# A change to a kernel

A Trainium2 kernel in raw Bass. Each change is traced through the code before it is run; then its result is given, and at the end why.

## The kernel

This version passes the check below. Parts that the changes do not touch are left out, as marked.

~~~python
from contextlib import ExitStack
import concourse.bass as bass
# ... lines 3 to 8 stand in the diff
AX = mybir.AxisListType
LN_EXP = "natural_log_exp_and_others"
P = 128
D = 512
DC = D // P
B = 8
L = 128
TOK = B * L
HALF = TOK // 2
HB = B // 2
H = 4
INTER = 1792
NM = INTER // P
E = 4
RANK = 8
EPS = 1e-5
FUTURE = 1e30
CH = 1024
N_IN = 11
N_CONV = 6
IN_CHUNKS = (N_IN + 1) // 2
# ... lines 30 to 36 stand in the diff
    + tuple((m, hf) for m in range(4, N_IN) for hf in range(2))
CONV_ORDER = tuple((m, hf) for m, hf in IN_ORDER if 1 <= m <= N_CONV)
N_TAPS = 4
DT_LO = 32
N_CONST = 7
# ... lines 42 to 48 stand in the diff
    with es:
        def sb(name, shape, dt=F32):
# ... lines 51 to 69 stand in the diff
        xT = big[:, 8192:9216]
        bT = big[:, 9216:10240]
        dI = big[:, 10240:10752].rearrange("p (h q) -> p h q", h=H)
# ... lines 73 to 78 left out
        hid = big[:, :].rearrange("p (t n) -> p t n", t=B)
        hn = tmp[:, 0:1024].rearrange("p (b n) -> p b n", b=2)
# ... lines 81 to 89 left out
        x2T = tmp[:, 2560:3072]
# ... lines 91 to 121 left out
        bank = [es.enter_context(nc.psum_tensor(f"bank{i}", [P, D], F32)) for i in range(8)]
# ... lines 123 to 125 left out
        raw_in = [sem(f"raw_in{i}") for i in range(RAW)]
# ... lines 127 to 130 left out
        vec_setup = sem("vec_setup")
        idle_ok = sem("idle_ok")
        expa_ok = sem("expa_ok")
# ... lines 134 to 140 stand in the diff
        sp_rest, sp_sum, sp_abs, sp_relu, sp_exp, sp_ln = sem("sp_rest"), sem("sp_sum"), sem("sp_abs"), sem("sp_relu"), sem("sp_exp"), sem("sp_ln")
        dt_ok, a_ok, cs_ok = sem("dt_ok"), sem("a_ok"), sem("cs_ok")
        cv_init, cv_tap, cv_done = sem("cv_init"), sem("cv_tap"), sem("cv_done")
        s1_done, xb_ok, dec_exp = sem("s1_done"), sem("xb_ok"), sem("dec_exp")
        att_ok, attd_ok, y_ps, y_gated = sem("att_ok"), sem("attd_ok"), sem("y_ps"), sem("y_gated")
        y_hi, y_lo = sem("y_hi"), sem("y_lo")
        op_done, h_ok, hx_ok = sem("op_done"), sem("h_ok"), sem("hx_ok")
# ... lines 148 to 153 stand in the diff
            [sem(f"ln{i}_{what}") for i in (1, 2, 3)] for what in ("u", "st", "mv", "log", "rs", "out"))
        q_ps, q_ok, sc_ps, mx_ok, ex_ok = sem("q_ps"), sem("q_ok"), sem("sc_ps"), sem("mx_ok"), sem("ex_ok")
        rinv_ok, exT_ps, exT_ok, pv_ps = sem("rinv_ok"), sem("exT_ps"), sem("exT_ok"), sem("pv_ps")
        x2_ps, x2_ok, x2_hi, x2_lo = sem("x2_ps"), sem("x2_ok"), sem("x2_hi"), sem("x2_lo")
        route_ps, lg_step, z_step, zm_ok = sem("route_ps"), sem("lg_step"), sem("z_step"), sem("zm_ok")
        zmT_ps, zmT_ok, ffn_ps = sem("zmT_ps"), sem("zmT_ok"), sem("ffn_ps")
        block = es.enter_context(nc.Block())
        def tok(b):
# ... lines 162 to 167 stand in the diff
            return ap.rearrange("p (c q) -> p c q", c=DC)
        def context(t):
            return (big[:, bass.ds(t * (NM * P), D)], big[:, bass.ds(t * (NM * P) + D, D)])
        @block.sync
        def _(sp):
            def load_chunk(n):
                sp.dma_start(raw[:, raw_slot(n), :], wstream[n]).then_inc(raw_in[raw_slot(n)], 16)
# ... lines 175 to 186 left out
            load_chunk(2)
            for dst, src in ((dsk[:, :], d_skip.partition_broadcast(P)),
                             (ln2r, ln2_w.partition_broadcast(P)), (ga[:, :, :], gate_lora),
# ... lines 190 to 210 stand in the diff
                    sp.wait_ge(ctx_in[t % 2], 32 * (t // 2))
                keyT, key = context(t)
                sp.dma_start(keyT, ctxT[t]).then_inc(ctx_in[t % 2], 16)
# ... lines 214 to 216 left out
        def _(pool):
# ... lines 218 to 232 left out
            def lo_part(n, dst, hi):
                pool.wait_ge(w_hi, n + 1)
                pool.tensor_tensor(dst, raw[:, raw_slot(n), :], hi.bitcast(F32), ALU.subtract).then_inc(w_lo, 1)
# ... lines 236 to 262 left out
            def residual(b):
                pool.wait_ge(h_ok, b + 1)
                pool.tensor_tensor(rows[:, b, :], rows[:, b, :], acc[:, b % 2, :], ALU.add).then_inc(hx_ok, 1)
# ... lines 266 to 272 stand in the diff
                if b >= 1:
                    residual(b - 1)
# ... lines 275 to 285 stand in the diff
            return IN_ORDER.index(CONV_ORDER[i])
# ... lines 287 to 289 left out
        def three_pass(pe, ps, a_hi, a_lo, b_hi, b_lo, first, last):
            pe.matmul(ps, a_hi, b_lo, start=first, stop=False)
            pe.matmul(ps, a_hi, b_hi, start=False, stop=False)
            return pe.matmul(ps, a_lo, b_hi, start=False, stop=last)
        @block.tensor
        def _(pe):
# ... lines 296 to 365 left out
            def out_proj(b):
# ... lines 367 to 369 left out
                pe.wait_ge(y_lo, b + 1)
                if b >= 2:
# ... lines 372 to 384 stand in the diff
            def gate_up(par, hf, parts=(0, 1)):
                for g in parts:
                    for c in range(DC):
# ... lines 388 to 394 stand in the diff
                for _ in range(count):
                    pe.matmul(bank[bk][:, :], weights, values, start=True, stop=True)
# ... lines 397 to 423 left out
            for b in range(B + 1):
# ... lines 425 to 428 left out
                if b == B - 1:
                    pe.wait_ge(w_lo, LOOP_CHUNK)
                    pe.wait_ge(h2_lo, HB)
                    gate_up(0, 0, (0,))
# ... lines 433 to 468 stand in the diff
                pe.wait_ge(ln_out[0], t + 1)
                for c in range(DC):
                    mm = pe.transpose(bank[2][:, bass.ts(c, P)], u1[:, bass.ts(c, P)], ident[:, :])
                mm.then_inc(q_ps, 1)
            def attend(t, par):
                pe.wait_ge(q_ok, t + 1)
                pe.wait_ge(ctx_in[par], 16 * (t + 2 - par))
                keyT, _ = context(t)
                for c in range(DC):
                    mm = pe.matmul(bank[4][:, 0:P], qT[:, bass.ts(c, P)], blocks(keyT)[:, c, :],
# ... lines 479 to 487 left out
            def turn_x2(t, par):
                pe.wait_ge(ln_out[1], t + 1)
                for c in range(DC):
                    mm = pe.transpose(bank[3][:, bass.ts(c, P)], u2[:, par, bass.ts(c, P)], ident[:, :])
                mm.then_inc(x2_ps, 1)
            def route(t, bk=7):
                pe.wait_ge(x2_ok, t + 1)
                for c in range(DC):
                    mm = pe.matmul(bank[bk][:, 0:E + E * RANK], x2T[:, bass.ts(c, P)], ga[:, c, :],
                                   start=(c == 0), stop=(c == DC - 1))
                mm.then_inc(route_ps, 1)
# ... lines 499 to 511 stand in the diff
                pe.transpose(bank[7][:, P:2 * P], zm, ident[:, :]).then_inc(zmT_ps, 1)
            def lora(t, bk=6):
                pe.wait_ge(zmT_ok, t + 1)
                pe.matmul(bank[bk][:, :], zmT[:, :], lbS[:, :], start=False, stop=True).then_inc(ffn_ps, 1)
            def tail(t, par, d=True, a=True, f=True, first_d=False, first_f=False):
# ... lines 517 to 537 left out
                if d:
# ... lines 539 to 545 stand in the diff
            tail(2, 0, first_f=True)
            with pe.Fori(1, B // 2 - 1) as j:
# ... lines 548 to 568 left out
            route(last - 1)
# ... lines 570 to 576 stand in the diff
            base(last, bk=0)
            turn_z(last)
            lora(last, bk=0)
# ... lines 580 to 587 stand in the diff
                    act.wait_ge(ip_done, last_of_chunk(n - 2) + 1)
                hi_part(n, ringS[:, n % 2, 0, :])
# ... lines 590 to 639 left out
            def decay(b):
# ... lines 641 to 645 left out
                for h in range(H):
                    act.activation(dec[:, b % 2, h, :], bank[b % 2][:, bass.ts(h, L)], ACT.Exp,
# ... lines 648 to 661 stand in the diff
                act.wait_ge(raw_in[raw_slot(0)], 16)
                act.activation(ringS[:, 0, 0, q_], raw[:, raw_slot(0), q_], ACT.Copy).then_inc(w0_hi, 1)
# ... lines 664 to 707 left out
            decay(1)
# ... lines 709 to 721 stand in the diff
                    norm2(b - 1)
                if b == 3:
# ... lines 724 to 757 stand in the diff
                act.activation(hidS[:, par, 0, :], big[:, bass.ds(t * (NM * P), NM * P)], ACT.Copy) \
                    .then_inc(hid_hi, 1)
# ... lines 760 to 783 left out
            def tail(t, par, a=True, f=True, g=True, split=True, first_split=False):
# ... lines 785 to 799 left out
                    copy_z(t - 2)
# ... lines 801 to 808 stand in the diff
# ... lines 809 to 834 left out
        def _(v):
# ... lines 836 to 845 left out
            def low(t, src, hi_ready, done):
                v.wait_ge(hi_ready, t + 1)
                v.tensor_tensor(token_cols(t, 1), blocks(src), token_cols(t, 0).bitcast(F32),
                                ALU.subtract).then_inc(done, 1)
# ... lines 850 to 922 left out
            def gate_y(b):
                v.wait_ge(y_ps, b + 1)
                if b == 0:
# ... lines 926 to 931 stand in the diff
                    v.wait_ge(h2_ps, b - 1)
                v.tensor_tensor(acc[:, b % 2, :], bank[2 + b % 2][:, :], rows[:, b, :], ALU.add).then_inc(h_ok, 1)
            def norm2(b):
                v.wait_ge(rs2, b + 1)
                v.wait_ge(hx_ok, b + 1)
                v.scalar_tensor_tensor(out=acc[:, b % 2, :], in0=acc[:, b % 2, :], scalar=rst[:, 1, b:b + 1],
                                       in1=ln2r, op0=ALU.mult, op1=ALU.mult).then_inc(hn2, 1)
            att(0)
            att(1)
# ... lines 941 to 982 stand in the diff
                                hidS[:, par, 0, :].bitcast(F32), ALU.subtract).then_inc(hid_lo, 1)
# ... lines 984 to 1020 left out
            def add_ffn(t, par, u=u3, bk=6, stored_tiles=None):
                v.wait_ge(ffn_ps, t + 1)
                if stored_tiles is not None:
                    v.wait_ge(stored, 16 * stored_tiles)
# ... lines 1025 to 1034 stand in the diff
            def add_attention(t, par):
# ... lines 1036 to 1041 left out
            def tail(t, par, a=True, f=True, g=True, split=True, first_g=False):
# ... lines 1043 to 1060 left out
                if a:
                    add_attention(t - 1, 1 - par)
                    moments(1, t - 1, u2[:, 1 - par, :])
# ... lines 1064 to 1069 stand in the diff
            tail(4, 0)
            with v.Fori(2, B // 2 - 1) as j:
# ... lines 1072 to 1127 left out
    wstream = np.concatenate([w_in, w_out, ring[0:2], np.stack(loop)])
# ... lines 1129 to 1145 left out
        args.append(nc.dram_tensor(name, a.shape, F32, kind="ExternalInput").ap())
# ... lines 1147 to 1150 left out
~~~

## The check

Each version is built for the chip and then run in the instruction-level simulator with its race detector on. The run must end, and the outputs must be finite and agree with the reference within bounds. A version can fail by a data race, a semaphore race, a deadlock, NaN or inf, wrong values, a read of memory that it has not written, or a refusal by the build. The simulator fills memory that was never written with NaN and refuses most reads of bytes that still belong to an earlier tile. The race detector takes semaphore waits and drains, with what follows from them, as order. Queue order serves between TensorE's matmuls and transposes, except in the row-tile case below; on another engine it does not order a compute instruction's write after an earlier compute instruction's read, whatever the distance. It also counts as data races, when nothing orders them, two engines on one PSUM bank and 32-partition quadrant, reads included; two matmuls from different row tiles of one tiling mode into one bank and quadrant; and two Pool instructions in which different Q7 cores both read or both write the same 16 partitions, the cores being counted from each operand's start partition. A wait on an engine's compute instruction covers its earlier compute instructions. Most reads of SBUF or PSUM bytes last written under another tensor's name are refused, padding included.

## Change 1, to the kernel above

~~~diff
--- before.py
+++ after.py
@@ -3,6 +3,7 @@
 from concourse import mybir
 F32 = mybir.dt.float32
 F32R = mybir.dt.float32r
+U8 = mybir.dt.uint8
 BF16 = mybir.dt.bfloat16
 ALU = mybir.AluOpType
 ACT = mybir.ActivationFunctionType
@@ -30,7 +31,23 @@
 OUT_CHUNK = IN_CHUNKS
 GU_CHUNK = OUT_CHUNK + 2
 LOOP_CHUNK = GU_CHUNK + 2
-RAW = 3
+RAW = 4
+N_GROUP = NM
+G0 = 2
+HALF_K = DC // 2 * P
+B11, B21, B22, T1, T2, T3, T4 = range(7)
+A11, A12, A22, S1, S2, S3, S4 = range(7)
+PRODUCTS = ((A11, B11), (S2, T2), (S1, T1), (S3, T3), (S4, B22), (A22, T4), (A12, B21))
+P1, P6, P5, P7, P3, P4, P2 = range(7)
+WD_SET = tuple(moving for _, moving in PRODUCTS)
+RING = (0, 1, 4, 5, 2, 3, 6, 7)
+GATE_ORDER = (3, 1, 2, 0)
+POOL_WD = (0, 2, 4)
+MOVING_AT = 0
+STATION_AT = MOVING_AT + 7 * 2 * CH
+SIDE_AT = STATION_AT + 7 * CH
+RAW_AT = SIDE_AT + 4 * CH
+ARENA = RAW_AT + RAW * CH
 SEGS = ((0, 8), (8, 10), (10, 12), (12, 14))
 END_SEGS = ((0, 8), (8, 9), (9, 10), (10, 11), (11, 14))
 IN_ORDER = tuple((m, hf) for hf in range(2) for m in range(4)) \
@@ -42,7 +59,15 @@
 def last_of_chunk(n):
     return max(i for i, (m, hf) in enumerate(IN_ORDER) if m // 2 == n)
 def raw_slot(n):
-    return (n - LOOP_CHUNK) % RAW
+    return n % RAW
+def group_load(g):
+    return LOOP_CHUNK - G0 + g
+def wd_load(i):
+    return group_load(N_GROUP) + i
+def base_load(i):
+    return wd_load(NM // 2) + i
+def landed(n):
+    return 16 * (n // RAW + 1)
 def build(nc, x, ctx, ctxT, wstream, conv_w, conv_b, a_log, d_skip, dt_bias, ln1_w, ln2_w,
           gate_lora, expert_bias, lora_b, out):
     es = ExitStack()
@@ -51,19 +76,36 @@
             return es.enter_context(nc.sbuf_tensor(name, shape, dt))
         def sem(name):
             return es.enter_context(nc.semaphore(name))
-        cols_t = sb("cols", [P, 2 * 2 * DC * HALF], F32R)
-        cols = cols_t[:, :].rearrange("p (b s n) -> p b s n", b=2, s=2)
-        colsT = cols_t[:, :].rearrange("p (b s c t) -> p b s c t", b=2, s=2, c=DC)
-        hidS = cols[:, :, :, 0:NM * P]
-        x2S = cols[:, :, :, NM * P:NM * P + 2 * P]
-        wdS_t = sb("wdS", [P, 2 * NM * D], F32R)
-        wdS = wdS_t[:, :].rearrange("p (s n) -> p s n", s=2)
-        ringS_t = sb("ringS", [P, 2 * 2 * CH], F32R)
-        ringS = ringS_t[:, :].rearrange("p (b s n) -> p b s n", b=2, s=2)
+        arena = -(-nc.sbuf_base // 32) * 32
+        sb("arena", [P, 4 * ARENA], U8)
+        def at(name, word, shape, dt=F32):
+            return nc.alloc_sbuf_tensor_at(name, shape, dt, offset=arena + 4 * word)
+        moving_t = at("moving", MOVING_AT, [P, 7 * 2 * CH], F32R)
+        movingS = moving_t[:, :].rearrange("p (m s c n) -> p m s c n", m=7, s=2, c=2)
+        wdS = moving_t[:, :].rearrange("p (m s n) -> p m s n", m=7, s=2)
+        colsT = moving_t[:, 0:2 * 2 * DC * HALF].rearrange("p (b s c t) -> p b s c t", b=2, s=2, c=DC)
+        station_t = at("station", STATION_AT, [P, 2 * 2 * NM * P], F32R)
+        groupS = station_t[:, :].rearrange("p (b s n) -> p b s n", b=2, s=2)
+        hidS = groupS
+        yS = station_t[:, 0:3 * CH].rearrange("p (b s n) -> p b s n", b=3, s=2)
+        ringS = station_t[:, 3 * CH:7 * CH].rearrange("p (b s n) -> p b s n", b=2, s=2)
+        side_t = at("side", SIDE_AT, [P, 4 * CH], F32R)
+        sideS = side_t[:, :].rearrange("p (s n) -> p s n", s=2)
+        side = at("side_f32", SIDE_AT, [P, 4 * CH])
+        raw = at("raw", RAW_AT, [P, RAW, CH])
+        rawS = at("rawS", RAW_AT, [P, RAW * CH], F32R)
+        b12S = rawS[:, 0:2 * CH].rearrange("p (s c n) -> p s c n", s=2, c=2)
+        x2S = rawS[:, CH:2 * CH].rearrange("p (s n) -> p s n", s=2)
         rows = sb("rows", [P, B, D])
         big = sb("big", [P, NM * TOK])
-        raw = sb("raw", [P, RAW, CH])
         tmp = sb("tmp", [P, 7 * D])
+        sums = side[:, 0:CH]
+        sg = tmp[:, 0:4 * D].rearrange("p (k n) -> p k n", k=4)
+        part1 = (tmp[:, 4 * D:5 * D], tmp[:, 5 * D:6 * D])
+        u2u3 = (tmp[:, 6 * D:7 * D], side[:, 4 * D:5 * D])
+        u4 = (side[:, 5 * D:6 * D], side[:, 6 * D:7 * D])
+        c22 = (side[:, 2 * D:3 * D], side[:, 3 * D:4 * D])
+        tf = (tmp[:, 4 * D:6 * D], tmp[:, 4 * D:6 * D], side[:, 2 * D:4 * D], tmp[:, 4 * D:6 * D])
         szT = big[:, 0:4096].rearrange("p (h t) -> p h t", h=H)
         lb = big[0:3 * E * RANK, 0:D]
         cT = big[:, 4096:8192].rearrange("p (h t) -> p h t", h=H)
@@ -134,7 +176,6 @@
         w_hi = sem("w_hi")
         w0_hi, w0_lo, dt_lo = sem("w0_hi"), sem("w0_lo"), sem("dt_lo")
         w_lo = sem("w_lo")
-        ring_lo = sem("ring_lo")
         sq1, lr1, rs1, hn1 = sem("sq1"), sem("lr1"), sem("rs1"), sem("hn1")
         hT_ps, hT_hi, hT_lo = sem("hT_ps"), sem("hT_hi"), sem("hT_lo")
         ip_done, z_done = sem("ip_done"), sem("z_done")
@@ -148,6 +189,15 @@
         sq2, lr2, rs2, hn2 = sem("sq2"), sem("lr2"), sem("rs2"), sem("hn2")
         h2_ps, h2_hi, h2_lo = sem("h2_ps"), sem("h2_hi"), sem("h2_lo")
         gu_done, sg_ok, hid_ok = sem("gu_done"), sem("sg_ok"), sem("hid_ok")
+        t_step, t_diff, t3_ok, t_f32, t_hi, t_lo = sem("t_step"), sem("t_diff"), sem("t3_ok"), sem("t_f32"), sem("t_hi"), sem("t_lo")
+        g_sum, g_hi, g_lo = sem("g_sum"), sem("g_hi"), sem("g_lo")
+        st_done, st_p1, st_u2, st_u4, st_u3 = sem("st_done"), sem("st_p1"), sem("st_u2"), sem("st_u4"), sem("st_u3")
+        st_c22, st_c12, st_c21, st_c11 = sem("st_c22"), sem("st_c12"), sem("st_c21"), sem("st_c11")
+        consumed = (st_p1, st_u2, st_c22, st_u3, st_c12, st_c21, st_c11)
+        gate_ok, up11_ok, up_ok = sem("gate_ok"), sem("up11_ok"), sem("up_ok")
+        wd_hi, wd_lo, wd_lo2 = sem("wd_hi"), sem("wd_lo"), sem("wd_lo2")
+        bw_hi, bw_lo = sem("bw_hi"), sem("bw_lo")
+        hid0_hi, hid0_lo = sem("hid0_hi"), sem("hid0_lo")
         lb_ok = sem("lb_ok")
         hid_hi, hid_lo, down_ps = sem("hid_hi"), sem("hid_lo"), sem("down_ps")
         ln_u, ln_st, ln_mv, ln_log, ln_rs, ln_out = (
@@ -162,6 +212,30 @@
             return bass.ts(b, L)
         def token_cols(t, part):
             return colsT[:, t // HB, part, :, bass.ts(t % HB, P)]
+        def h2_cols(t, part):
+            q = bass.ts(t % HB, P)
+            if t < HB:
+                return (movingS[:, B11:B21 + 1, part, :, q],)
+            return (b12S[:, part, :, q], movingS[:, B22, part, :, q])
+        def h2_src(t, bk):
+            src = bank[bk][:, :].rearrange("p (g c q) -> p g c q", g=2, c=2)
+            return (src,) if t < HB else (src[:, 0, :, :], src[:, 1, :, :])
+        def h2_bank(t):
+            return 4 if t <= HB else t
+        def classic(hf, part, c):
+            if hf == 0:
+                return movingS[:, (B11, B21)[c // 2], part, c % 2, :]
+            return b12S[:, part, c, :] if c < 2 else movingS[:, B22, part, c - 2, :]
+        def t_f32_of(t):
+            return tf[t - HB].rearrange("p (m c q) -> p m c q", m=4, c=2)
+        def t_cols(t, part):
+            return movingS[:, T1:T4 + 1, part, :, bass.ts(t - HB, P)]
+        def hid_block(m, hf):
+            return hid[:, HB * hf:HB * (hf + 1), bass.ts(m, P)]
+        def product_bank(g, n):
+            return bank[RING[(7 * (g - G0) + n) % 8]][:, :]
+        def wd(part, k):
+            return wdS[:, WD_SET[k // 2], part, bass.ts(k % 2, D)]
         def half(hf):
             return bass.ts(hf, HALF)
         def blocks(ap):
@@ -190,21 +264,42 @@
                              *((lb[bass.ts(i, E * RANK), :], lora_b) for i in range(3)),
                              (eb[:, :], expert_bias.partition_broadcast(P))):
                 sp.dma_start(dst, src).then_inc(const_in, 16)
+            load_chunk(3)
             for n in range(RAW, LOOP_CHUNK):
                 sp.wait_ge(w_lo, n - RAW + 1)
                 load_chunk(n)
-            for i in range(RAW):
-                sp.wait_ge(w_lo, LOOP_CHUNK + i - RAW + 1)
-                load_chunk(LOOP_CHUNK + i)
-            with sp.Fori(1, NM // 2) as j:
-                chunks = [sp.snap(3 * j + (LOOP_CHUNK + i)) for i in range(RAW)]
-                for i in range(RAW):
-                    if i == 0:
-                        sp.wait_ge(w_lo, j + LOOP_CHUNK)
-                    else:
-                        sp.wait_ge(ring_lo, 2 * j + (i - 2))
-                    sp.dma_start(raw[:, i, :], wstream[bass.ds(chunks[i], 1)]
-                                 .rearrange("a p n -> (a p) n")).then_inc(raw_in[i], 16)
+            for g in range(G0, N_GROUP):
+                n = group_load(g)
+                if n - RAW < LOOP_CHUNK - 2:
+                    sp.wait_ge(w_lo, n - RAW + 1)
+                elif n - RAW < LOOP_CHUNK:
+                    sp.wait_ge(gu_done, 4)
+                    sp.wait_ge(t3_ok, HB)
+                else:
+                    sp.wait_ge(g_sum, 4 * (g - RAW - G0 + 1))
+                    sp.wait_ge(g_lo, 4 * (g - RAW - G0) + 2)
+                first = LOOP_CHUNK + 3 * (g // 2 - 1) + 1
+                sp.dma_start(raw[:, raw_slot(n), :].rearrange("p (a n) -> p a n", a=2),
+                             wstream[first:first + 2, :, bass.ts(g % 2, D)].rearrange("a p n -> p a n")) \
+                    .then_inc(raw_in[raw_slot(n)], 16)
+            def wait_wd_lo(sp, j):
+                if j in POOL_WD:
+                    sp.wait_ge(wd_lo2, POOL_WD.index(j) + 1)
+                else:
+                    sp.wait_ge(wd_lo, j - sum(i < j for i in POOL_WD) + 1)
+            for j in range(NM // 2):
+                n, g = wd_load(j), N_GROUP - RAW + j
+                if g < N_GROUP:
+                    sp.wait_ge(g_sum, 4 * (g - G0 + 1))
+                    sp.wait_ge(g_lo, 4 * (g - G0) + 2)
+                else:
+                    wait_wd_lo(sp, j - RAW)
+                sp.dma_start(raw[:, raw_slot(n), :], wstream[LOOP_CHUNK + 3 * j]).then_inc(raw_in[raw_slot(n)], 16)
+            for i in range(2):
+                n = base_load(i)
+                wait_wd_lo(sp, NM // 2 - RAW + i)
+                sp.dma_start(raw[:, raw_slot(n), :], wstream[LOOP_CHUNK + 3 * (NM // 2 - 1) + 1 + i]) \
+                    .then_inc(raw_in[raw_slot(n)], 16)
             for t in range(B):
                 sp.wait_ge(hid_lo, t + 1)
                 if t >= 2:
@@ -266,7 +361,7 @@
             skip(0)
             skip(1)
             for i in range(2):
-                lo_part(OUT_CHUNK + i, wdS[:, 1, bass.ts(i, CH)], wdS[:, 0, bass.ts(i, CH)])
+                lo_part(OUT_CHUNK + i, sideS[:, 1, bass.ts(i, CH)], sideS[:, 0, bass.ts(i, CH)])
             for b in range(B + 1):
                 if b + 2 < B:
                     skip(b + 2)
@@ -275,11 +370,63 @@
                 if b == 4:
                     for i in range(2):
                         lo_part(GU_CHUNK + i, ringS[:, i, 1, :], ringS[:, i, 0, :])
+            def t_low(t):
+                pool.wait_ge(t_hi, t - HB + 1)
+                pool.tensor_tensor(t_cols(t, 1), t_f32_of(t), t_cols(t, 0).bitcast(F32), ALU.subtract).then_inc(t_lo, 1)
+            def t3_rest(t):
+                f = t_f32_of(t)[:, 2, :, :]
+                pool.wait_ge(t_diff, t - HB + 1)
+                pool.tensor_tensor(f, f, b12S[:, 1, :, bass.ts(t - HB, P)].bitcast(F32), ALU.subtract).then_inc(t3_ok, 1)
+            def weight_sums(g):
+                i, n = g - G0, group_load(g)
+                m0, m1 = raw[:, raw_slot(n), 0:D], raw[:, raw_slot(n), D:2 * D]
+                a11, a12, a21, a22 = m0[:, 0:HALF_K], m0[:, HALF_K:D], m1[:, 0:HALF_K], m1[:, HALF_K:D]
+                s1, s2, s3, s4 = (sums[:, bass.ts(k, HALF_K)] for k in range(4))
+                pool.wait_ge(raw_in[raw_slot(n)], landed(n))
+                if i == 0:
+                    pool.wait_ge(op_done, B)
+                else:
+                    pool.wait_ge(g_lo, 4 * i)
+                pool.tensor_tensor(s1, a21, a22, ALU.add).then_inc(g_sum, 1)
+                pool.tensor_tensor(s3, a11, a21, ALU.subtract).then_inc(g_sum, 1)
+                pool.wait_ge(g_sum, 4 * i + 1)
+                pool.tensor_tensor(s2, s1, a11, ALU.subtract).then_inc(g_sum, 1)
+                pool.wait_ge(g_sum, 4 * i + 3)
+                pool.tensor_tensor(s4, a12, s2, ALU.subtract).then_inc(g_sum, 1)
+            def up_product(g, k, ready, value):
+                i, j = g - G0, g // 2
+                m, hf = 2 * j + k // 2, k % 2
+                pool.wait_ge(ready, i + 1)
+                pool.wait_ge(gate_ok, 4 * (i // 2) + GATE_ORDER.index(k) + 1)
+                pool.tensor_tensor(hid_block(m, hf), blocks(sg[:, k, :]), blocks(value), ALU.mult).then_inc(up_ok, 1)
+            def wd_low(j):
+                n = wd_load(j)
+                pool.wait_ge(wd_hi, j + 1)
+                pool.tensor_tensor(wdS[:, WD_SET[j], 1, :], raw[:, raw_slot(n), :],
+                                   wdS[:, WD_SET[j], 0, :].bitcast(F32), ALU.subtract).then_inc(wd_lo2, 1)
+            t3_rest(HB)
+            t_low(HB)
+            t3_rest(HB + 1)
+            t_low(HB + 1)
+            weight_sums(G0)
+            t3_rest(HB + 2)
+            t_low(HB + 2)
+            t3_rest(HB + 3)
+            t_low(HB + 3)
+            for g in range(G0, N_GROUP):
+                if g + 1 < N_GROUP:
+                    weight_sums(g + 1)
+                else:
+                    wd_low(POOL_WD[0])
+                if g % 2 == 1:
+                    up_product(g, 3, st_c22, c22[1])
+                    up_product(g, 1, st_c12, u4[1])
+                    if g < N_GROUP - 1:
+                        up_product(g, 2, st_c21, u2u3[1])
+            wd_low(POOL_WD[1])
+            wd_low(POOL_WD[2])
+            pool.wait_ge(st_c21, N_GROUP - G0)
             pool.memset(zm, 0.0).then_inc(zm_clear, 1)
-            with pool.Fori(0, NM // 2) as j:
-                pool.wait_ge(w_hi, 3 * j + (LOOP_CHUNK + 1))
-                pool.tensor_tensor(wdS_t[:, bass.ds(j * CH + NM * D, CH)], raw[:, 0, :],
-                                   wdS_t[:, bass.ds(j * CH, CH)].bitcast(F32), ALU.subtract).then_inc(w_lo, 1)
         N_DVE_IP = 2 + 2 * N_CONV
         IN_BANK = [2 + n % 6 if n <= N_DVE_IP else (7, 2, 3, 4)[(n - N_DVE_IP - 1) % 4] for n in range(2 * N_IN)]
         def conv_product(i):
@@ -372,13 +519,14 @@
                     pe.wait_ge(h_ok, b - 1)
                 for c in range(DC):
                     mm = three_pass(pe, bank[2 + b % 2][:, :],
-                                    token_cols(b, 0)[:, c, :], token_cols(b, 1)[:, c, :],
-                                    wdS[:, 0, bass.ts(c, D)], wdS[:, 1, bass.ts(c, D)], c == 0, c == DC - 1)
+                                    yS[:, b % 3, 0, bass.ts(c, P)], yS[:, b % 3, 1, bass.ts(c, P)],
+                                    sideS[:, 0, bass.ts(c, D)], sideS[:, 1, bass.ts(c, D)], c == 0, c == DC - 1)
                 mm.then_inc(op_done, 1)
-            def turn_h2(b, bk):
+            def turn_h2(b):
+                bk = h2_bank(b)
                 pe.wait_ge(hn2, b + 1)
                 if b >= 1:
-                    pe.wait_ge(h2_lo, b if bk == 4 else B - 2)
+                    pe.wait_ge(h2_lo, min(b, HB + 1))
                 for c in range(DC):
                     mm = pe.transpose(bank[bk][:, bass.ts(c, P)], acc[:, b % 2, bass.ts(c, P)], ident[:, :])
                 mm.then_inc(h2_ps, 1)
@@ -388,7 +536,7 @@
                         col = g * D + c * P
                         mm = three_pass(pe, bank[4 * par + 2 * hf + g][:, :],
                                         ringS[:, par, 0, col:col + P], ringS[:, par, 1, col:col + P],
-                                        colsT[:, hf, 0, c, :], colsT[:, hf, 1, c, :], c == 0, c == DC - 1)
+                                        classic(hf, 0, c), classic(hf, 1, c), c == 0, c == DC - 1)
                 if g == 1:
                     mm.then_inc(gu_done, 1)
             def keep_warm(count, bk, weights, values):
@@ -433,36 +581,66 @@
                 if b == B:
                     gate_up(0, 0, (1,))
                 if b >= 3:
-                    turn_h2(b - 3, 4)
+                    turn_h2(b - 3)
                 if b >= 1:
                     out_proj(b - 1)
                 if b < 3:
                     scores_of(b + 2)
+            def strassen(g):
+                i, buf = g - G0, g % 2
+                for n, (a, m) in enumerate(PRODUCTS):
+                    q = 7 * i + n
+                    if n == 0:
+                        pe.wait_ge(g_lo, 4 * i + 2)
+                    if n == 1:
+                        pe.wait_ge(g_lo, 4 * i + 4)
+                        if i == 0:
+                            pe.wait_ge(t_lo, HB)
+                    if q < 8:
+                        pe.wait_ge(hid_ok, q // 2 + 1)
+                    else:
+                        pe.wait_ge(consumed[(q - 8) % 7], (q - 8) // 7 + 1)
+                    for c in range(2):
+                        w = bass.ds(a * HALF_K + c * P, P)
+                        mm = three_pass(pe, product_bank(g, n), groupS[:, buf, 0, w], groupS[:, buf, 1, w],
+                                        movingS[:, m, 0, c, :], movingS[:, m, 1, c, :], c == 0, c == 1)
+                    mm.then_inc(st_done, 1)
             pe.wait_ge(h2_lo, B - 2)
+            pe.wait_ge(t_step, 3)
             gate_up(1, 0, (0,))
-            turn_h2(B - 2, 6)
-            turn_h2(B - 1, 7)
+            turn_h2(B - 2)
+            turn_h2(B - 1)
+            pe.wait_ge(t_step, 7)
             gate_up(1, 0, (1,))
             pe.wait_ge(h2_lo, B)
             gate_up(0, 1)
+            pe.wait_ge(t_step, 15)
             gate_up(1, 1)
-            with pe.Fori(1, NM // 2) as j:
-                for hf in range(2):
-                    for par in range(2):
-                        if hf == 0:
-                            pe.wait_ge(ring_lo, 2 * j + (par - 1))
-                        pe.wait_ge(hid_ok, 4 * j + (2 * hf + par - 3))
-                        gate_up(par, hf)
+            for g in range(G0, N_GROUP):
+                strassen(g)
             def down(t, par, seg, first_use, segs=SEGS):
                 k0, k1 = segs[seg]
+                first_tile = first_use and par == 0
                 if k0 == 0:
-                    pe.wait_ge(hid_lo, t + 1)
+                    if first_use:
+                        q = 7 * (N_GROUP - G0) // 8 * 8 + RING.index(par) - 8 * (RING.index(par) >= 7 * (N_GROUP - G0) % 8)
+                        pe.wait_ge(consumed[q % 7], q // 7 + 1)
+                    if first_tile:
+                        pe.wait_ge(hid0_lo, 1)
+                    else:
+                        pe.wait_ge(hid_lo, t + 1)
                     if not first_use:
                         pe.wait_ge(ln_u[0], t - 1)
                 for k in range(k0, k1):
+                    if first_tile and k % 2 == 0:
+                        if k // 2 in POOL_WD:
+                            pe.wait_ge(wd_lo2, POOL_WD.index(k // 2) + 1)
+                        else:
+                            pe.wait_ge(wd_lo, k // 2 - sum(i < k // 2 for i in POOL_WD) + 1)
+                    if first_tile and k == NM - 2:
+                        pe.wait_ge(hid_lo, 1)
                     mm = three_pass(pe, bank[par][:, :], hidS[:, par, 0, bass.ts(k, P)],
-                                    hidS[:, par, 1, bass.ts(k, P)], wdS[:, 0, bass.ts(k, D)],
-                                    wdS[:, 1, bass.ts(k, D)], k == 0, k == NM - 1)
+                                    hidS[:, par, 1, bass.ts(k, P)], wd(0, k), wd(1, k), k == 0, k == NM - 1)
                 if k1 == NM:
                     mm.then_inc(down_ps, 1)
             def turn_x1(t):
@@ -499,13 +677,12 @@
             def base(t, first_use=False, bk=6):
                 pe.wait_ge(x2_lo, t + 1)
                 if first_use:
-                    pe.wait_ge(ring_lo, NM)
+                    pe.wait_ge(bw_lo, 2)
                 elif bk == 6:
                     pe.wait_ge(ln_u[2], t)
                 for c in range(DC):
-                    b_, q = c // 2, bass.ts(c % 2, P)
-                    three_pass(pe, bank[bk][:, :], x2S[:, b_, 0, q], x2S[:, b_, 1, q],
-                               ringS[:, c // 2, 0, bass.ts(c % 2, D)], ringS[:, c // 2, 1, bass.ts(c % 2, D)],
+                    q, k = bass.ts(c, P), bass.ts(c, D)
+                    three_pass(pe, bank[bk][:, :], x2S[:, 0, q], x2S[:, 1, q], sideS[:, 0, k], sideS[:, 1, k],
                                c == 0, False)
             def turn_z(t):
                 pe.wait_ge(zm_ok, t + 1)
@@ -539,7 +716,6 @@
                     down(t, par, 3, first_d)
                 if f:
                     lora(t - 2)
-            pe.wait_ge(w_lo, LOOP_CHUNK + NM // 2)
             pe.wait_ge(lb_ok, 2)
             tail(0, 0, a=False, f=False, first_d=True)
             tail(1, 1, f=False, first_d=True)
@@ -570,7 +746,7 @@
             mix(last)
             base(last - 1)
             turn_x2(last, 1)
-            keep_warm(4, 2, wdS[:, 0, 0:P], wdS[:, 0, 0:D])
+            keep_warm(4, 2, wd(0, 0)[:, 0:P], wd(0, 0))
             turn_z(last - 1)
             route(last, bk=1)
             lora(last - 1)
@@ -580,8 +756,7 @@
         @block.scalar
         def _(act):
             def hi_part(n, dst):
-                landed = sum(raw_slot(i) == raw_slot(n) for i in range(n + 1))
-                act.wait_ge(raw_in[raw_slot(n)], 16 * landed)
+                act.wait_ge(raw_in[raw_slot(n)], landed(n))
                 act.activation(dst, raw[:, raw_slot(n), :], ACT.Copy).then_inc(w_hi, 1)
             def ring_hi(n):
                 if n >= 2:
@@ -648,14 +823,20 @@
                                    bias=xb[:, b % 2, P + h:P + h + 1], scale=-1.0).then_inc(dec_exp, 1)
             def hi_of_y(b):
                 act.wait_ge(y_gated, b + 1)
-                act.activation(token_cols(b, 0), blocks(hn[:, b % 2, :]), ACT.Copy).then_inc(y_hi, 1)
+                act.activation(yS[:, b % 3, 0, :], hn[:, b % 2, :], ACT.Copy).then_inc(y_hi, 1)
             def norm2(b):
                 act.wait_ge(h_ok, b + 1)
                 squares(1, b, acc[:, b % 2, :], sq2)
                 rms(1, b, b + 1, sq2, lr2, rs2)
-            def hi_of_h2(b, bk):
+            def hi_of_h2(b):
                 act.wait_ge(h2_ps, b + 1)
-                act.activation(token_cols(b, 0), blocks(bank[bk][:, :]), ACT.Copy).then_inc(h2_hi, 1)
+                for dst, src in zip(h2_cols(b, 0), h2_src(b, h2_bank(b))):
+                    done = act.activation(dst, src, ACT.Copy)
+                done.then_inc(h2_hi, 1)
+            def hi_of_t(t):
+                act.wait_ge(t_f32, t - HB + 1)
+                act.wait_ge(t3_ok, t - HB + 1)
+                act.activation(t_cols(t, 0), t_f32_of(t), ACT.Copy).then_inc(t_hi, 1)
             act.preload_act_table_set(LN_EXP)
             def first_hi(q):
                 q_ = bass.ts(q, D)
@@ -709,13 +890,13 @@
             for i in range(4, 2 * H):
                 z_silu(i)
                 if i in (4, 5):
-                    hi_part(OUT_CHUNK + i - 4, wdS[:, 0, bass.ts(i - 4, CH)])
+                    hi_part(OUT_CHUNK + i - 4, sideS[:, 0, bass.ts(i - 4, CH)])
             act.preload_act_table_set(LN_EXP)
             for b in range(B + 1):
                 if b < B:
                     hi_of_y(b)
                 if b >= 3:
-                    hi_of_h2(b - 3, 4)
+                    hi_of_h2(b - 3)
                 if b + 2 < B:
                     decay(b + 2)
                 if b >= 1:
@@ -724,34 +905,90 @@
                     for i in range(2):
                         act.wait_ge(ip_done, 2 * N_IN)
                         hi_part(GU_CHUNK + i, ringS[:, i, 0, :])
-            hi_of_h2(B - 2, 6)
-            hi_of_h2(B - 1, 7)
-            def sg(v, par, hf, first_use):
+            hi_of_h2(B - 2)
+            hi_of_t(HB)
+            hi_of_h2(B - 1)
+            hi_of_t(HB + 1)
+            def sg_classic(v, par, hf):
                 act.wait_ge(gu_done, v + 1)
-                if not first_use:
+                if v >= 2:
                     act.wait_ge(hid_ok, v - 1)
                 act.activation(hn[:, par, :], bank[4 * par + 2 * hf][:, :], ACT.Silu).then_inc(sg_ok, 1)
-            landed = [sum(raw_slot(n) == i for n in range(LOOP_CHUNK)) for i in range(RAW)]
-            def loop_hi(j, i, dst):
-                act.wait_ge(raw_in[i], 16 * j + 16 * (landed[i] + 1))
-                act.activation(dst, raw[:, i, :], ACT.Copy).then_inc(w_hi, 1)
-            def pair(j, first_use, last=False):
-                sg(4 * j, 0, 0, first_use)
-                sg(4 * j + 1, 1, 0, first_use)
-                loop_hi(j, 0, wdS_t[:, bass.ds(j * CH, CH)])
-                if last:
-                    act.wait_ge(hid_ok, 2 * NM - 2)
-                    act.activation(hidS[:, 0, 0, :], big[:, 0:NM * P], ACT.Copy).then_inc(hid_hi, 1)
-                sg(4 * j + 2, 0, 1, False)
-                loop_hi(j, 1, ringS[:, 0, 0, :])
-                sg(4 * j + 3, 1, 1, False)
-            pair(0, True)
-            loop_hi(0, 2, ringS[:, 1, 0, :])
-            with act.Fori(1, NM // 2 - 1) as j:
-                pair(j, False)
-                loop_hi(j, 2, ringS[:, 1, 0, :])
-            pair(NM // 2 - 1, False, last=True)
-            loop_hi(NM // 2 - 1, 2, ringS[:, 1, 0, :])
+            def weight_hi(g):
+                i, n, buf = g - G0, group_load(g), g % 2
+                act.wait_ge(raw_in[raw_slot(n)], landed(n))
+                if i == 0:
+                    act.wait_ge(op_done, B)
+                elif i == 1:
+                    act.wait_ge(gu_done, 4)
+                else:
+                    act.wait_ge(st_done, 7 * (i - 1))
+                act.activation(groupS[:, buf, 0, 0:D], raw[:, raw_slot(n), 0:D], ACT.Copy).then_inc(g_hi, 1)
+                act.activation(groupS[:, buf, 0, D:D + HALF_K], raw[:, raw_slot(n), D + HALF_K:2 * D], ACT.Copy) \
+                    .then_inc(g_hi, 1)
+            def sums_hi(g):
+                i, buf = g - G0, g % 2
+                act.wait_ge(g_sum, 4 * (i + 1))
+                act.activation(groupS[:, buf, 0, D + HALF_K:7 * HALF_K], sums, ACT.Copy).then_inc(g_hi, 1)
+            def copy_p1(g):
+                i, buf = g - G0, g % 2
+                act.wait_ge(st_done, 7 * i + P1 + 1)
+                if i < 2:
+                    act.wait_ge(t_lo, HB)
+                elif buf == 1:
+                    act.wait_ge(up11_ok, i // 2)
+                act.activation(part1[buf], product_bank(g, P1), ACT.Copy).then_inc(st_p1, 1)
+            def gate_silu(g, k, ready, value):
+                i = g - G0
+                act.wait_ge(ready, i + 1)
+                if k == GATE_ORDER[0]:
+                    if i >= 2:
+                        act.wait_ge(up_ok, 3 * (i // 2))
+                        act.wait_ge(up11_ok, i // 2)
+                    else:
+                        act.wait_ge(hid_ok, 4)
+                act.activation(sg[:, k, :], value, ACT.Silu).then_inc(gate_ok, 1)
+            def wd_high(j):
+                n = wd_load(j)
+                act.wait_ge(raw_in[raw_slot(n)], landed(n))
+                act.wait_ge(st_done, 7 * (N_GROUP - 1 - G0) + j + 1)
+                act.activation(wdS[:, WD_SET[j], 0, :], raw[:, raw_slot(n), :], ACT.Copy).then_inc(wd_hi, 1)
+            def bw_high(i):
+                n = base_load(i)
+                act.wait_ge(raw_in[raw_slot(n)], landed(n))
+                act.activation(sideS[:, 0, bass.ts(i, CH)], raw[:, raw_slot(n), :], ACT.Copy).then_inc(bw_hi, 1)
+            sg_classic(0, 0, 0)
+            weight_hi(G0)
+            hi_of_t(HB + 2)
+            sg_classic(1, 1, 0)
+            hi_of_t(HB + 3)
+            sums_hi(G0)
+            sg_classic(2, 0, 1)
+            sg_classic(3, 1, 1)
+            for g in range(G0, N_GROUP):
+                i, buf = g - G0, g % 2
+                last = g == N_GROUP - 1
+                if not last:
+                    weight_hi(g + 1)
+                copy_p1(g)
+                if not last:
+                    sums_hi(g + 1)
+                else:
+                    wd_high(0)
+                    act.wait_ge(st_done, 7 * i)
+                    act.wait_ge(up_ok, 3 * (i // 2))
+                    act.wait_ge(up11_ok, i // 2)
+                    act.activation(hidS[:, 0, 0, 0:(NM - 2) * P], big[:, 0:(NM - 2) * P], ACT.Copy).then_inc(hid0_hi, 1)
+                    for j in range(1, NM // 2 - 1):
+                        wd_high(j)
+                if buf == 0:
+                    gate_silu(g, 3, st_c22, c22[0])
+                    gate_silu(g, 1, st_c12, u4[0])
+                    gate_silu(g, 2, st_c21, u2u3[0])
+                    gate_silu(g, 0, st_c11, part1[0])
+            act.wait_ge(up11_ok, N_GROUP // 2)
+            act.activation(hidS[:, 0, 0, (NM - 2) * P:NM * P], big[:, (NM - 2) * P:NM * P], ACT.Copy).then_inc(hid_hi, 1)
+            wd_high(NM // 2 - 1)
             def split_hid(t, par, first_use=False):
                 if not first_use:
                     act.wait_ge(down_ps, t - 1)
@@ -801,8 +1038,10 @@
                 if a:
                     rstd(1, t - 1)
             act.preload_act_table_set(LN_EXP)
-            act.wait_ge(hid_ok, 2 * NM)
+            act.wait_ge(up_ok, 3 * (NM // 2 - 1) - 1)
             tail(0, 0, a=False, f=False, g=False, first_split=True)
+            bw_high(0)
+            bw_high(1)
             tail(1, 1, f=False, g=False)
             tail(2, 0, g=False)
             with act.Fori(1, B // 2 - 1) as j:
@@ -926,6 +1165,39 @@
                     v.wait_ge(z_done, 2 * H)
                 v.tensor_tensor(blocks(hn[:, b % 2, :]), blocks(bank[7][:, :]), szT[:, :, tok(b)], ALU.mult) \
                     .then_inc(y_gated, 1)
+            def low_y(b):
+                v.wait_ge(y_hi, b + 1)
+                v.tensor_tensor(yS[:, b % 3, 1, :], hn[:, b % 2, :], yS[:, b % 3, 0, :].bitcast(F32), ALU.subtract) \
+                    .then_inc(y_lo, 1)
+            def low_h2(b):
+                v.wait_ge(h2_hi, b + 1)
+                for hi, lo, src in zip(h2_cols(b, 0), h2_cols(b, 1), h2_src(b, h2_bank(b))):
+                    done = v.tensor_tensor(lo, src, hi.bitcast(F32), ALU.subtract)
+                done.then_inc(h2_lo, 1)
+            def token_sums(t):
+                i, q = t - HB, bass.ts(t - HB, P)
+                b12, b22 = h2_src(t, h2_bank(t))
+                f = t_f32_of(t)
+                b11 = [movingS[:, B11, part, :, q].bitcast(F32) for part in range(2)]
+                b21 = [movingS[:, B21, part, :, q].bitcast(F32) for part in range(2)]
+                if i == 0:
+                    v.wait_ge(h2_ps, t + 1)
+                    v.wait_ge(dec_exp, H * B)
+                if i in (1, 3):
+                    v.wait_ge(t_lo, (1, None, 2)[i - 1])
+                if i == 2:
+                    v.wait_ge(op_done, B)
+                v.tensor_tensor(f[:, 0, :, :], b12, b11[0], ALU.subtract).then_inc(t_step, 1)
+                v.wait_ge(h2_lo, t + 1)
+                v.tensor_tensor(f[:, 2, :, :], b22, b12S[:, 0, :, q].bitcast(F32), ALU.subtract).then_inc(t_diff, 1)
+                v.wait_ge(t_step, 4 * i + 1)
+                v.tensor_tensor(f[:, 0, :, :], f[:, 0, :, :], b11[1], ALU.subtract).then_inc(t_step, 1)
+                v.wait_ge(t_step, 4 * i + 2)
+                v.tensor_tensor(f[:, 1, :, :], b22, f[:, 0, :, :], ALU.subtract).then_inc(t_step, 1)
+                v.wait_ge(t_step, 4 * i + 3)
+                v.tensor_tensor(f[:, 3, :, :], f[:, 1, :, :], b21[0], ALU.subtract).then_inc(t_step, 1)
+                v.wait_ge(t_step, 4 * i + 4)
+                v.tensor_tensor(f[:, 3, :, :], f[:, 3, :, :], b21[1], ALU.subtract).then_inc(t_f32, 1)
             def add_h(b):
                 v.wait_ge(op_done, b + 1)
                 if b >= 2:
@@ -941,42 +1213,107 @@
             for b in range(B + 1):
                 if b < B:
                     gate_y(b)
-                    low(b, hn[:, b % 2, :], y_hi, y_lo)
+                    low_y(b)
                 if b >= 3:
-                    low(b - 3, bank[4][:, :], h2_hi, h2_lo)
+                    low_h2(b - 3)
                 if b >= 2:
                     norm2(b - 2)
                 if b + 2 < B:
                     att(b + 2)
                 if b >= 1:
                     add_h(b - 1)
+            token_sums(HB)
             norm2(B - 1)
-            low(B - 2, bank[6][:, :], h2_hi, h2_lo)
-            low(B - 1, bank[7][:, :], h2_hi, h2_lo)
+            low_h2(B - 2)
+            token_sums(HB + 1)
+            low_h2(B - 1)
             def hidden(n, m, par, hf):
-                dst = hid[:, HB * hf:HB * (hf + 1), bass.ds(m * P, P)]
                 v.wait_ge(sg_ok, n + 1)
-                v.tensor_tensor(dst, blocks(hn[:, par, :]), blocks(bank[4 * par + 2 * hf + 1][:, :]), ALU.mult) \
-                    .then_inc(hid_ok, 1)
-            def ring_low(j, par):
-                v.wait_ge(w_hi, 3 * j + (LOOP_CHUNK + par + 2))
-                v.tensor_tensor(ringS[:, par, 1, :], raw[:, par + 1, :], ringS[:, par, 0, :].bitcast(F32),
-                                ALU.subtract).then_inc(ring_lo, 1)
-            def pair(j, last=False):
-                hidden(4 * j, 2 * j, 0, 0)
-                hidden(4 * j + 1, 2 * j + 1, 1, 0)
+                v.tensor_tensor(hid_block(m, hf), blocks(hn[:, par, :]), blocks(bank[4 * par + 2 * hf + 1][:, :]),
+                                ALU.mult).then_inc(hid_ok, 1)
+            def weight_lo(g):
+                i, n, buf = g - G0, group_load(g), g % 2
+                for k, (lo, hi) in enumerate(((0, D), (D, D + HALF_K))):
+                    src = raw[:, raw_slot(n), 0:D] if k == 0 else raw[:, raw_slot(n), D + HALF_K:2 * D]
+                    v.wait_ge(g_hi, 3 * i + k + 1)
+                    v.tensor_tensor(groupS[:, buf, 1, lo:hi], src, groupS[:, buf, 0, lo:hi].bitcast(F32), ALU.subtract) \
+                        .then_inc(g_lo, 1)
+            def sums_lo(g, k):
+                i, buf = g - G0, g % 2
+                q = bass.ds(D + HALF_K + k * D, D)
+                v.wait_ge(g_hi, 3 * (i + 1))
+                if i == 0 and k == 1:
+                    v.wait_ge(gu_done, 3)
+                v.tensor_tensor(groupS[:, buf, 1, q], sums[:, bass.ts(k, D)], groupS[:, buf, 0, q].bitcast(F32),
+                                ALU.subtract).then_inc(g_lo, 1)
+            def combine(g, n, dst, other, done, op=ALU.add):
+                v.wait_ge(st_done, 7 * (g - G0) + n + 1)
+                v.tensor_tensor(dst, other, product_bank(g, n), op).then_inc(done, 1)
+            def up_first(g):
+                v.wait_ge(gate_ok, 4 * ((g - G0) // 2 + 1))
+                v.wait_ge(st_c11, g - G0 + 1)
+                v.tensor_tensor(hid_block(2 * (g // 2), 0), blocks(sg[:, 0, :]), blocks(part1[1]), ALU.mult)                     .then_inc(up11_ok, 1)
+            def wd_low(j):
+                n = wd_load(j)
+                v.wait_ge(wd_hi, j + 1)
+                v.tensor_tensor(wdS[:, WD_SET[j], 1, :], raw[:, raw_slot(n), :],
+                                wdS[:, WD_SET[j], 0, :].bitcast(F32), ALU.subtract).then_inc(wd_lo, 1)
+            def bw_low(i):
+                n = base_load(i)
+                v.wait_ge(bw_hi, i + 1)
+                v.tensor_tensor(sideS[:, 1, bass.ts(i, CH)], raw[:, raw_slot(n), :],
+                                sideS[:, 0, bass.ts(i, CH)].bitcast(F32), ALU.subtract).then_inc(bw_lo, 1)
+            hidden(0, 0, 0, 0)
+            token_sums(HB + 2)
+            weight_lo(G0)
+            hidden(1, 1, 1, 0)
+            token_sums(HB + 3)
+            sums_lo(G0, 0)
+            hidden(2, 0, 0, 1)
+            sums_lo(G0, 1)
+            hidden(3, 1, 1, 1)
+            for g in range(G0, N_GROUP):
+                i, buf = g - G0, g % 2
+                last = g == N_GROUP - 1
+                if not last:
+                    weight_lo(g + 1)
+                if i >= 2:
+                    if buf == 0:
+                        v.wait_ge(gate_ok, 4 * (i // 2))
+                    else:
+                        v.wait_ge(up_ok, 3 * (i // 2))
+                v.wait_ge(st_p1, i + 1)
+                combine(g, P6, u2u3[buf], part1[buf], st_u2)
+                v.wait_ge(st_u2, i + 1)
+                combine(g, P5, u4[buf], u2u3[buf], st_u4)
+                if not last:
+                    sums_lo(g + 1, 0)
+                else:
+                    v.wait_ge(hid0_hi, 1)
+                    v.tensor_tensor(hidS[:, 0, 1, 0:(NM - 2) * P], big[:, 0:(NM - 2) * P],
+                                    hidS[:, 0, 0, 0:(NM - 2) * P].bitcast(F32), ALU.subtract).then_inc(hid0_lo, 1)
+                combine(g, P7, u2u3[buf], u2u3[buf], st_u3)
+                v.wait_ge(st_u3, i + 1)
+                combine(g, P5, c22[buf], u2u3[buf], st_c22)
+                v.wait_ge(st_u4, i + 1)
+                combine(g, P3, u4[buf], u4[buf], st_c12)
+                if not last:
+                    sums_lo(g + 1, 1)
+                else:
+                    wd_low(1)
+                combine(g, P4, u2u3[buf], u2u3[buf], st_c21, ALU.subtract)
+                combine(g, P2, part1[buf], part1[buf], st_c11)
                 if last:
-                    v.wait_ge(hid_hi, 1)
-                    v.tensor_tensor(hidS[:, 0, 1, :], big[:, 0:NM * P], hidS[:, 0, 0, :].bitcast(F32),
-                                    ALU.subtract).then_inc(hid_lo, 1)
-                hidden(4 * j + 2, 2 * j, 0, 1)
-                ring_low(j, 0)
-                hidden(4 * j + 3, 2 * j + 1, 1, 1)
-            with v.Fori(0, NM // 2 - 1) as j:
-                pair(j)
-                ring_low(j, 1)
-            pair(NM // 2 - 1, last=True)
-            ring_low(NM // 2 - 1, 1)
+                    v.wait_ge(st_c21, i + 1)
+                    v.tensor_tensor(hid_block(NM - 1, 0), blocks(sg[:, 2, :]), blocks(u2u3[1]), ALU.mult)
+                if buf == 1:
+                    up_first(g)
+            v.wait_ge(hid_hi, 1)
+            v.tensor_tensor(hidS[:, 0, 1, (NM - 2) * P:NM * P], big[:, (NM - 2) * P:NM * P],
+                            hidS[:, 0, 0, (NM - 2) * P:NM * P].bitcast(F32), ALU.subtract).then_inc(hid_lo, 1)
+            for j in range(3, NM // 2):
+                if j not in POOL_WD:
+                    wd_low(j)
             def split_hid(t, par):
                 v.wait_ge(hid_hi, t + 1)
                 v.tensor_tensor(hidS[:, par, 1, :], big[:, bass.ds(t * (NM * P), NM * P)],
@@ -1025,10 +1362,9 @@
                 v.tensor_tensor(u, bank[bk][:, :], u2[:, par, :], ALU.add).then_inc(ln_u[2], 1)
             def split_x2(t):
                 v.wait_ge(x2_ok, t + 1)
-                src = x2T.rearrange("p (b n) -> p b n", b=2)
-                v.tensor_copy(x2S[:, :, 0, :], src).then_inc(x2_hi, 1)
+                v.tensor_copy(x2S[:, 0, :], x2T).then_inc(x2_hi, 1)
                 v.wait_ge(x2_hi, t + 1)
-                v.tensor_tensor(x2S[:, :, 1, :], src, x2S[:, :, 0, :].bitcast(F32), ALU.subtract).then_inc(x2_lo, 1)
+                v.tensor_tensor(x2S[:, 1, :], x2T, x2S[:, 0, :].bitcast(F32), ALU.subtract).then_inc(x2_lo, 1)
             def row_max(t):
                 v.wait_ge(sc_ps, t + 1)
                 v.tensor_reduce(sm[:, 0:1], bank[4][:, 0:P], AX.X, ALU.max, negate=True).then_inc(mx_ok, 1)
@@ -1064,6 +1400,8 @@
                     normed(1, t - 1, u2[:, 1 - par, :])
             v.wait_ge(zm_clear, 1)
             tail(0, 0, a=False, f=False, g=False)
+            bw_low(0)
+            bw_low(1)
             tail(1, 1, f=False, g=False)
             tail(2, 0, g=False)
             tail(3, 1, first_g=True)
~~~

### Trace

1. The hunks in order.
 - Constants: RAW 3→4, NM=14, groups g=2..13, the seven products, RING, arena offsets.
 - Load helpers: raw_slot = n%4, landed(n) = 16*(n//4+1).
 - Buffers: one U8 arena; moving, station, side, raw and rawS placed by `alloc_sbuf_tensor_at` as overlapping names.
 - Semaphores: ring_lo goes; t_*, g_*, st_*, wd_*, bw_*, hid0_* arrive.
 - SP: loads of groups, down weights, base weights.
 - Pool: T sums, weight sums, three up products, three wd lows.
 - PE: yS/sideS operands, turn_h2 banks, strassen, down waits.
 - ScalarE and VectorE: the matching hi, lo and combine steps.

2. Arena size. MOVING 14336 words, STATION 7168, SIDE 4096, RAW 4096, in all 29696 words = 118784 bytes. Removed: cols 2*2*4*512 = 8192 words, wdS 14336, ringS 4096, raw 3072 = 29696 words. The totals are equal, so growth is only the 32-byte rounding.

3. Load counts. OUT_CHUNK=6, GU_CHUNK=8, LOOP_CHUNK=10. group_load(g)=8+g, so g=2 gives n=10 and g=13 gives 21; wd_load(0)=22..28; base_load=29,30. Every n occurs once, and slot n%4 has its (n//4+1)th load, which matches landed. DRAM chunks: `first = 10+3*(g//2-1)+1`: g=2 gives 11, the two ring chunks of j=0; g=13 gives 26. wd at 10+3j ends at 28; base at 10+18+1=29,30. Consistent with the old 3j+LOOP_CHUNK+i order.

4. Raw reuse by SP. n=10 waits w_lo≥7 (chunk 6), n=11 waits w_lo≥8 (chunk 7). n=12 (slot 0, old chunk 8) and n=13 wait gu_done≥4 and t3_ok≥4, because b12S occupies words 0..2047 of raw, slots 0 and 1. For g=6 (n=14, slot 2, held g=2): g_sum≥4, g_lo≥2. In weight_lo the two g_lo increments are the raw readers; sums_lo reads `sums`. The ScalarE weight_hi reads precede them through g_hi. Closed.

5. b12S over slots 0 and 1. Chunks 8 and 9 sit in those slots: n=8 is slot 0, n=9 slot 1. Their lo_part in Pool runs at b==4. The first b12S write is hi_of_h2(4), in iteration b=7 of ScalarE, after h2_ps≥5. Is it ordered after Pool's reads? PE's gate_up(0,0,(0,)) at b==7 waits w_lo≥10, before turn_h2(4) in that iteration, and that transpose increments h2_ps to 5. A wait on w_lo≥10 followed by h2_ps gives the order. The DMA completion for those chunks comes through hi_part. Closed.

6. h2 banks. h2_bank: t≤4 → bank 4, 5→5, 6→6, 7→7. turn_h2(5) at b=8 writes bank 5; the PE wait is h2_lo≥min(5,5)=5, so bank 4 is done by VectorE. But token_sums(4) also reads bank 4, after the loop. gate_up(1,0,(0,)) writes bank 4 and waits t_step≥3. For t=4, f0 reads b12 (step 1), f0 −b11[1] (step 2), f1 reads b22 (step 3); t_diff reads b22 between steps 1 and 2 in VectorE order, and a wait on the engine's later instruction covers it. Closed. gate_up(1,0,(1,)) writes bank 5 after t_step≥7: i=1 gives 4 per token, so 4+3=7. gate_up(0,1) writes banks 2,3. gate_up(1,1) writes 6 and 7 after 15 = 12+3, covering t=7; t=6 is covered too.

7. Is t_step 4 per token? Steps: f0, f0, f1, f3 → t_step four times, then t_f32. Yes; the later waits 4i+1..4i+4 agree.

8. Deadlock test at that stage. VectorE order: token_sums(4), norm2(7), low_h2(6), token_sums(5), low_h2(7), hidden(0), token_sums(6), weight_lo(2), hidden(1), token_sums(7). token_sums(5) waits t_lo≥1: Pool t_low(4) needs t_hi≥1; ScalarE runs hi_of_h2(6), hi_of_t(4), needing t_f32≥1 and t3_ok≥1. hi_of_h2(6) needs turn_h2(6), after gate_up(1,0,(0,)), after t_step≥3: met by token_sums(4). Its wait h2_lo≥6 is met in the loop. turn_h2(6) needs hn2≥7: norm2(6) is in iteration b=8. turn_h2(7) needs norm2(7), after token_sums(4). gate_up(1,0,(1,)) needs token_sums(5), which needs hi_of_t(4). hi_of_h2(7) needs turn_h2(7), before that wait. Pool's weight_sums(2) needs chunk 10, then t3_rest(6) after it. No cycle. ScalarE weight_hi(2) waits op_done≥8. sums_hi(2) needs g_sum≥4 from Pool, which comes before t3_rest(6); hi_of_t(7) needs Pool t3_rest(7), which follows t_low(6), needing hi_of_t(6). token_sums(7) waits t_lo≥2: (1,None,2)[2]=2. Fine.

9. tf buffers: tf[0], [1], [3] share tmp words 2048..3071; tf[2] is side words 1024..2047. token 5 waits t_lo≥1; token 7 waits t_lo≥2; side words hold out weights, guarded by op_done≥8. Could tmp 2048.. hold earlier data? The wait dec_exp≥32 serves that; the layout lines are left out.

10. sums (side words 0..1023) after op_done; station: groupS buffer 0 is words 0..3583 over yS (0..3071) and ringS[0] (3072..5119). Group 2 weight_hi writes 0..767: op_done guards. sums_hi(2) writes D+HALF_K=768..1791, within part 0; part 1 starts at 1792. sums_lo k=1 writes 1792+1280..1792+1791 = 3072..3583, over ringS[0] part 0; it waits gu_done≥3, after gate_up(0,1). gate_up order gives counts 1:(0,0), 2:(1,0), 3:(0,1). sums_lo k=0 ends at 3071. Group 3 writes 3584 on, after gu_done≥4; its sums_hi follows. All close.

11. Strassen PSUM. q<8 waits hid_ok≥q//2+1: RING pairs 0,1 | 4,5 | 2,3 | 6,7 match hidden 0..3. q≥8 waits consumed[(q-8)%7]. P5 is read twice: st_u4 then st_c22; consumed[2]=st_c22, the later. P1: st_p1. P7: st_u3. P3: st_c12. Order by PRODUCTS index agrees. Cycle check: product n=1 of group i+1 is q=8, needs st_p1≥1; P7 (n=3, q=10) needs st_c22≥1, which needs group i's first four products. No cycle.

12. Numerics: f0 = B12−B11 (T1), f1 = B22−f0 (T2), f2 = B22−B12 (T3), f3 = T2−B21 (T4). S1=a21+a22, S2=S1−a11, S3=a11−a21, S4=a12−S2. U2=P1+P6, U3=U2+P7, U4=U2+P5, C22=U3+P5, C12=U4+P3, C21=U3−P4, C11=P1+P2. This is the Winograd form, A22 times T4 subtracted. The stationary list A11,A12,A22 is words 0,256,512: raw m0 = a11,a12 and D+HALF_K of raw is a22. But a_block contraction: chunk c within HALF_K=256 is two K chunks of 128 output columns; m0 cols c*128 for c=0..3 are k chunks. a11 is m0 with k chunks 0,1; the gate for m, up for the other? The load slices `bass.ts(g % 2, D)` of chunks 11,12: ring chunk j holds gate and up of one m (col=g*D+c*P). So g even takes both m gates; g odd both ups. C11 = m0, tokens half 0: k=0 → m=2j, hf=0. C12 → k=1, C21 → k=2, C22 → k=3. Agrees.

13. Elementwise buffers. part1 buf 0 is the gate's C11 until gate_silu; copy_p1 for the next even group is on ScalarE after gate_silu(g,0), in queue order only. That is a write after a read on one engine: does anything order it? copy_p1(g=4) waits st_done≥15, t_lo not. PE's q=14 waits consumed[6]=st_c11≥1... the read is gate_silu(2,0), gate_ok=4. Group 4's weight_hi waits st_done; VectorE waits gate_ok≥4 at i=2, after group 3's up_first(3), which already waits gate_ok≥4. PE's q=14 waits consumed[(14-8)%7=6]→st_c11≥1; group 4's n=0 also waits g_lo≥10, weight_lo(4), which VectorE runs in iteration g=3 before up_first(3). But iteration g=3 on VectorE combines st_c22 etc. without gate_ok (i=1). So g_lo≥10 does not carry gate_ok. Yet copy_p1(4) comes after sums_hi(4), waiting g_sum≥12; Pool's weight_sums(4) precedes up_product(3). VectorE's wait on g_hi≥7 covers ScalarE's earlier ones, so g_lo≥10 → PE → st_done≥15 → copy_p1(4). Closed. part1[1]: up11_ok for buf 1. sg: up_ok and up11_ok.

14. u2u3[0] read by gate_silu(2,2), overwritten by VectorE combine(4,P6) after gate_ok≥4. u2u3[1]: up_ok≥3*(i//2); up_product 3,1,2 makes three. c22 and u4 likewise. The last group's up k=2 is VectorE's, so Pool's up_ok total is 3*6−1=17, matching `up_ok, 3*(NM//2-1)-1`=17.

15. sums reuse: weight_sums(g+1) waits g_lo≥4i, all four lows of the previous group; g_hi readers precede through those waits. Pool s3 at i: distinct regions. Within Pool s2 waits s1; s4 waits s2's count.

16. Pool core rule: `two Pool instructions in which different Q7 cores both read or both write the same 16 partitions`; the Pool operands in this change start at partition 0 with 128 rows, so each core keeps its own partitions.

17. Last group. ScalarE copies hid tile 0 blocks m<12 after up_ok≥3*(11//2)=15 and up11_ok≥5. hidS buffer 0 is groupS buffer 0 (group 12, complete by st_done≥77). hidden tile 0 m 0,1 came from VectorE hid_ok; ScalarE waited hid_ok≥4. hidS part 1 starts at 1792, fine. wd_high(j) waits st_done≥77+j+1, the last group's product j, whose moving set WD_SET[j] is then free. wd_high(0) stands before the hid copy; weight DMA wd j=0: g=10, g_sum≥36,g_lo≥34. wd_high(4): n=26 needs wd_lo of j=0, Pool wd_lo2≥1, in iteration g=13 before up_product(13). ScalarE wd_high(5) waits for it; VectorE needs hid0_hi, done earlier. j=6, n=28, waits j=2: Pool wd_low(2) after up_products of 13. base 29 waits j=3: wd_lo≥2; `wait_wd_lo(NM//2-4+i)` = 3, 4. wd_low(3) follows hid_hi. Pool's up_product(13,1) needs st_c12; fine. wd_high(6) follows up11_ok≥6.

18. down's first use: q for par 0: 84//8*8=80, RING index 0; 84%8=4, so 80: consumed[80%7=3], q//7+1=12 → st_u3≥12. par 1: q=81 → consumed[4]. Both are the banks' last users. RING[4]=2: q=76, RING[5]=3: q=77; those readers precede on VectorE, and PE's later waits on ln_out follow. Tile 1's hidS[1] overlaps group 13's station words; split_hid(1) lines are left out for that buffer but st_done was waited by ScalarE's wd_high.

19. Base weights and x2S. sideS part 0 words 0..2047 overlaps sums and c22; bw_high runs after up_ok≥17 and after tail(0). st_done and Pool's up_product k=3 of c22[1] are covered by that. sums' last reader, sums_lo(13), is covered by g_lo and st_done. bw_low writes words 2048..4095 over u3/u4; Pool readers of u2u3[1], u4[1] are its own up_products: VectorE bw_low waits bw_hi, carrying up_ok≥17. VectorE's up of u2u3[1] for group 13 is on VectorE itself, an earlier read with the later write on the same engine; bw_low(1) writes 3072..4095 and bw_low(0) 2048..3071, where u2u3[1] (2048..2559) lies. up11_ok≥6 increments after it and ScalarE waited that before bw_high. Closed. x2S lies at raw words 1024..3071, slots 1 and 2: base loads 29 (slot 1), 30 (slot 2). split_x2(t) writes these while bw_low must have read raw. x2S first write is split_x2(0); in tail order it follows tail(1)'s start, after bw_low on VectorE, and x2_ok comes from PE's turn_x2 chain. The tail lines are left out.

20. Names: raw bytes written by DMA under `raw`, then written under `rawS` and read under `rawS` (b12S, x2S); side under `side_f32` and `side`: weights written under `side` and read so; sums, c22 under side_f32. bw_low reads `sideS` part 0 after bw_high wrote it. wdS and movingS are one tensor; colsT too. Each read has its own writer. keep_warm's wd(0,0) reads WD set 0, written.

21. The riskiest accesses are copy_p1's reuse of part1 (step 13) and b12S over raw (step 5), closed by g_lo with g_hi and by w_lo≥10. No step shows a failure; the residual risk lies in unprinted tail lines and the many overlaps. The forecast is a pass.

Verdict before the run: it passes the check (chance of passing: 66 in 100).

### Result

The version deadlocked.

~~~text
DeadlockException: Deadlock detected!
simulate(): machine quiescent with 45 timeline(s) still parked — deadlock:
  core 0 I-147: parked on SemWait { wait: SyncWait { sync_type: semaphore, id: 194, ant_name: Some("wd_lo"), wait_mode: sem_ge_imm, wait_value: Some(2), wait_reg: None }, receive_overhead_ns: 0 }
  core 0 I-1875: parked on SemWait { wait: SyncWait { sync_type: semaphore, id: 194, ant_name: Some("wd_lo"), wait_mode: sem_ge_imm, wait_value: Some(2), wait_reg: None }, receive_overhead_ns: 29 }
~~~

## Why change 1 failed

Another version passed the same check. Against the failing version:

~~~diff
--- before.py
+++ after.py
@@ -986,7 +986,7 @@
                     gate_silu(g, 1, st_c12, u4[0])
                     gate_silu(g, 2, st_c21, u2u3[0])
                     gate_silu(g, 0, st_c11, part1[0])
-            act.wait_ge(up11_ok, N_GROUP // 2)
+            act.wait_ge(up11_ok, NM // 2 - 1)
             act.activation(hidS[:, 0, 0, (NM - 2) * P:NM * P], big[:, (NM - 2) * P:NM * P], ACT.Copy).then_inc(hid_hi, 1)
             wd_high(NM // 2 - 1)
             def split_hid(t, par, first_use=False):
~~~

The unmet wait is on ScalarE, after the group loop: `act.wait_ge(up11_ok, N_GROUP // 2)`. With `N_GROUP = NM` = 14 it asks for 7. The only increment is in `up_first(g)`, which VectorE calls under `if buf == 1` for g in `range(G0, N_GROUP)`: g = 3, 5, 7, 9, 11, 13, so 6. Classic pair j = 0 adds none.

ScalarE stops before the copy that increments `hid_hi`. VectorE then parks at `v.wait_ge(hid_hi, 1)`, before `wd_low(3)`, so `wd_lo` holds only the increment from `wd_low(1)`. For down chunk 3, `wait_wd_lo` gives 3 − 2 + 1 = 2. The message shows two instructions parked on `wd_lo` ≥ 2: likely SP's wait for `base_load(0)` and PE's wait in `down(0, ...)` at k = 6. The message does not name the `up11_ok` wait.

The repair's `NM // 2 - 1` is 6. It is reached at `up_first(13)`, which covers the last block, so it cures the fault. The deciding rule is code arithmetic: a wait above the number of increments never returns. A chip would hang too; the Trainium skill's hang page lists unsatisfiable semaphore waits as a usual cause (not run).

The trace in hindsight. Step 17 went wrong. It says "wd_high(6) follows up11_ok≥6", and step 19 repeats that ScalarE waited for 6, but the printed wait is `N_GROUP // 2` = 7. The value the code ought to hold was put in place of the one it holds. Counting `up_first` over the odd g from 3 to 13 gives 6, and setting that beside 14 // 2 shows the hang. The neighbouring wait `act.wait_ge(up_ok, 3 * (NM // 2 - 1) - 1)`, which step 14 counted correctly as 17, carries the −1 that this wait lacks.

Step 19 also misplaces x2S: `rawS[:, CH:2 * CH]` is words 1024 to 2047, slot 1 alone, not slots 1 and 2. Step 18 says that the readers of products 76 and 77 precede on VectorE; product 77 is group 13's P1, which ScalarE reads in `copy_p1`, and VectorE follows it through its wait on `st_p1`. Step 21's claim that no step shows a failure rests on the misread number.

To carry over. When a loop starts at a nonzero group such as `G0`, count the increments of each semaphore by hand and compare that total with the evaluated constant of every wait after the loop, written out from the printed expression.
